# A change to a kernel

A Trainium2 kernel in raw Bass. Each change is traced through the code before it is run; then its result is given, and at the end why.

## The inputs

From the reference program:

~~~python
kernel_name = 'mk_adaln_d1_jaxref_r8_660649'
_drawn_inputs = setup_inputs
def setup_inputs(seed: int=0):
    np.random.seed(seed)
    _w = jnp.asarray
    def _L0_attn_setup():
        import jax, jax.numpy as jnp
        import numpy as np
        B, L, C = (4, 128, 128)
        H = 8
        D = C // H
        MAX_SAMPLES = 32
        HALF_S = MAX_SAMPLES // 2
        S = 2 * HALF_S + 1
        K = 64
        MAX_FREQ = 16.0
        MIN_FREQ = 1.0
        def _silu(v):
            return v * jax.nn.sigmoid(v)
        key = jax.random.key(seed)
        ks = jax.random.split(key, 6)
        x = jax.random.normal(ks[0], (B, L, C), dtype=jnp.float32)
        wave_w = jax.random.normal(ks[1], (2 * H, C), dtype=jnp.float32) * 0.02
        wave_b = jnp.zeros((2 * H,), dtype=jnp.float32)
        kernel_w = jax.random.normal(ks[2], (H * K, C), dtype=jnp.float32) * (0.1 / np.sqrt(C))
        kernel_b = jnp.zeros((H * K,), dtype=jnp.float32)
        out_w = jax.random.normal(ks[3], (C, C), dtype=jnp.float32) * (0.1 / np.sqrt(C))
        return {'x': x, 'wave_w': wave_w, 'wave_b': wave_b, 'kernel_w': kernel_w, 'kernel_b': kernel_b, 'out_w': out_w}
    _L0_attn_in = _L0_attn_setup()
    def _L0_ffn_setup():
        import jax, jax.numpy as jnp
        import numpy as np
        TOP_K = 2
        key = jax.random.key(seed)
        ks = jax.random.split(key, 5)
        B, S, H, E = (2, 128, 128, 8)
        return {'hidden_states': jax.random.normal(ks[0], (B, S, H), dtype=jnp.float32), 'router_w': jax.random.normal(ks[1], (E, H), dtype=jnp.float32) * 0.02, 'router_b': jax.random.normal(ks[2], (E,), dtype=jnp.float32) * 0.02, 'expert_w': jax.random.normal(ks[3], (E, H, H), dtype=jnp.float32) * 0.02, 'expert_b': jax.random.normal(ks[4], (E, H), dtype=jnp.float32) * 0.02}
    _L0_ffn_in = _L0_ffn_setup()
    _L0_c = _w((lambda *s: np.random.randn(*s).astype(np.float32) * 0.05)(16, 128))
    _L0_wmod = _w((lambda *s: np.random.randn(*s).astype(np.float32) * 0.05)(128, 6 * 128) * 128 ** (-0.5))
    _d = {'L0_attn_x': _L0_attn_in['x'], 'L0_attn_wave_w': _L0_attn_in['wave_w'], 'L0_attn_wave_b': _L0_attn_in['wave_b'], 'L0_attn_kernel_w': _L0_attn_in['kernel_w'], 'L0_attn_kernel_b': _L0_attn_in['kernel_b'], 'L0_attn_out_w': _L0_attn_in['out_w'], 'L0_ffn_router_w': _L0_ffn_in['router_w'], 'L0_ffn_router_b': _L0_ffn_in['router_b'], 'L0_ffn_expert_w': _L0_ffn_in['expert_w'], 'L0_ffn_expert_b': _L0_ffn_in['expert_b'], 'L0_c': _L0_c, 'L0_wmod': _L0_wmod}
    _x0 = _d['L0_attn_x']
    _d['L0_attn_x'] = jax.random.normal(jax.random.fold_in(jax.random.key(seed), 1), (16, 256, 128), dtype=_x0.dtype)
    del _x0
    return _d
def setup_inputs(seed=0):
    import zlib
    import numpy as np
    out = dict(_drawn_inputs(seed))
    spreads = {'L0_attn_wave_b': (0.0, 0.8), 'L0_attn_kernel_b': (0.0, 0.8)}
    factors = {'L0_attn_wave_w': 8.0,
     'L0_attn_kernel_w': 8.0,
     'L0_attn_out_w': 8.0,
     'L0_ffn_router_b': 2.758,
     'L0_ffn_expert_b': 8.0}
    for name, (base, spread) in spreads.items():
        noise = np.random.default_rng([zlib.crc32(name.encode()), seed]).standard_normal(out[name].shape)
        drawn = base * np.exp(spread * noise) if base else spread * noise
        out[name] = jnp.asarray(drawn.astype(out[name].dtype))
    for name, factor in factors.items():
        out[name] = (out[name] * factor).astype(out[name].dtype)
    return out
~~~

## The kernel

This version passes the check below. Parts that the changes do not touch are left out, as marked.

~~~python
from contextlib import ExitStack
import numpy as np
import concourse.bass as bass
from concourse import mybir
ALU = mybir.AluOpType
ACT = mybir.ActivationFunctionType
AX = mybir.AxisListType
F32 = mybir.dt.float32
BF16 = mybir.dt.bfloat16
I16 = mybir.dt.int16
P = 128
B, L, C = 16, 256, 128
LT = L // P
H, D = 8, 16
S, HALF = 33, 16
E = 8
EPS = 1e-5
NP = 3
NW = H * S
HG = 3
NG = -(-H // HG)
UNITS = ((0, 1),) + tuple((i, 2) for i in range(1, B - 1, 2)) + ((B - 1, 1),)
NU = len(UNITS)
BT = 2 * LT
BLK = 6
NB = -(-L // BLK)
SHIFT = (20, 28)
STAGES = ((5, 0, 21), (4, 4, 45), (3, 0, 50), (2, 0, 46), (1, 0, 44), (0, 0, 43))
NGRID = 50
WIDE = 64
ROWS = H + 1
RW = ROWS * S
MW = NB * BLK
END = 19
FREQ_MID, FREQ_T = 8.5, 7.5
PHASE = 16.0
ROUND = 12582912.0
# ... lines 38 to 52 left out
    bits = np.repeat(np.array([1 << k for k, _, _ in STAGES], np.int16), NGRID)
    c["bits"] = np.broadcast_to(bits, (P, len(STAGES) * NGRID)).copy()
    return c
PACKS = {
# ... lines 57 to 62 left out
def build(nc, t):
    ctx = ExitStack()
    with ctx:
        def sb(name, shape, dt=F32):
            return ctx.enter_context(nc.sbuf_tensor(name, shape, dt))
        def bank(name):
            return ctx.enter_context(nc.psum_tensor(name, [P, 512], F32))
        def sem(name):
            return ctx.enter_context(nc.semaphore(name))
        packs, at = {}, {}
        for pack, (rows, columns) in PACKS.items():
# ... lines 74 to 85 left out
        bits = sb("bits", [P, len(STAGES), NGRID], I16)
# ... lines 87 to 94 left out
        warm = sb("warm", [P, 512], BF16)
        cT = sb("cT", [P, B]); scT = sb("scT", [P, B])
        wmod = sb("wmod", [P, 6 * C])
        modT = sb("modT", [P, 6, B])
        gsT = sb("gsT", [P, B]); gaT = sb("gaT", [P, B])
        gar = sb("gar", [B, C]); gsr = sb("gsr", [B, C]); gaa = sb("gaa", [B, C])
        gab = sb("gab", [P, B, C])
        mhalf = sb("mhalf", [P, BT])
        x = sb("x", [P, B * LT, C])
        st1 = sb("st1", [P, BT, 6]); mv1 = sb("mv1", [P, BT, 2]); ve1 = sb("ve1", [P, BT]); rs1 = sb("rs1", [P, BT])
        mr1 = sb("mr1", [P, BT]); nm1 = sb("nm1", [P, BT])
        xn1 = sb("xn1", [P, BT, C])
        hT = sb("hT", [P, BT * P])
        hs = [sb(f"hs{i}", [P, BT, H, 2 * D]) for i in range(2)]
        T = [sb(f"T{i}", [P, BT, ROWS, WIDE]) for i in range(2)]
        th = sb("th", [P, BT, 2, H]); sums = sb("sums", [P, BT, 2])
        f = sb("f", [P, BT]); lp = sb("lp", [P, BT]); invf = sb("invf", [P, BT]); nlf = sb("nlf", [P, BT])
        u = sb("u", [P, BT, NGRID]); eI = sb("eI", [P, BT, NGRID], I16)
        sc = sb("sc", [P, BT, NB]); sf = sb("sf", [P, BT, NB]); near = sb("near", [P, BT, NB])
        mask = sb("mask", [P, len(STAGES), BT, NGRID], I16)
        lps = sb("lps", [P, BT, 2]); lpe = sb("lpe", [P, BT, 2])
        fe = sb("fe", [P, BT, 2 * END]); kap = sb("kap", [P, BT, 2, END])
        prod = sb("prod", [P, BT, 2, H, END]); endw = sb("endw", [P, BT, 2, H])
        c = sb("c", [P, BT, MW])
        AT = sb("AT", [P, BT, H, MW])
        A = [sb(f"A{i}", [P, LT, H, L]) for i in range(2)]
        aoT = sb("aoT", [P, BT * P])
        y = sb("y", [P, BT, C]); yg = sb("yg", [P, BT, C])
        st2 = sb("st2", [P, BT, 6]); mv2 = sb("mv2", [P, BT, 2]); ve2 = sb("ve2", [P, BT]); rs2 = sb("rs2", [P, BT])
        mr2 = sb("mr2", [P, BT]); nm2 = sb("nm2", [P, BT])
        xn2 = sb("xn2", [P, BT, C])
        h2T = sb("h2T", [P, BT * P])
        lg = sb("lg", [P, BT, E]); top = sb("top", [P, BT, E]); topi = sb("topi", [P, BT, E], mybir.dt.uint32)
        hit = sb("hit", [P, BT, 2, NP * E]); mk = sb("mk", [P, BT, NP * E])
        mkT = sb("mkT", [NP * E, BT * P], BF16)
        mkb = [sb(f"mkb{i}", [P, E, BT * P], BF16) for i in range(2)]
        hm = [sb(f"hm{i}", [P, E, L]) for i in range(2)]
        moeT = sb("moeT", [P, BT * P])
        scratch = nc.dram_tensor("mask_rows", (2, E, BT * P), BF16, kind="Internal").ap()
# ... lines 134 to 138 left out
        pL = bank("pL")
        d_c = sem("d_c"); d_wmod = sem("d_wmod"); d_early = sem("d_early"); d_late = sem("d_late"); d_kb = sem("d_kb")
        d_proj = sem("d_proj"); d_bits = sem("d_bits"); d_exp = sem("d_exp")
        d_x = [sem(f"d_x{i}") for i in range(NU)]
        d_gar = sem("d_gar"); d_gab = sem("d_gab")
        d_mk = sem("d_mk"); d_mkb = [sem(f"d_mkb{i}") for i in range(2)]
        d_out = sem("d_out")
        g_zero = sem("g_zero"); v_zero = sem("v_zero")
        v_kbp = sem("v_kbp"); v_ebp = sem("v_ebp"); v_modT = sem("v_modT"); v_gar = sem("v_gar")
        a_silc = sem("a_silc"); t_mod = sem("t_mod")
        v_bs1 = sem("v_bs1"); v_mv1 = sem("v_mv1"); g_ve1 = sem("g_ve1"); g_rs1 = sem("g_rs1"); a_xn1 = sem("a_xn1")
        v_bs2 = sem("v_bs2"); v_mv2 = sem("v_mv2"); g_ve2 = sem("g_ve2"); g_rs2 = sem("g_rs2"); a_xn2 = sem("a_xn2")
        g_mr1 = sem("g_mr1"); g_nm1 = sem("g_nm1"); g_mr2 = sem("g_mr2"); g_nm2 = sem("g_nm2")
        t_xT = sem("t_xT"); a_hT = sem("a_hT"); t_hb = sem("t_hb"); a_hs = sem("a_hs")
        t_row = sem("t_row"); a_row = sem("a_row"); a_th = sem("a_th")
        v_sum = sem("v_sum"); v_fp = sem("v_fp"); v_inv = sem("v_inv"); v_lin = sem("v_lin"); a_u = sem("a_u")
        v_sR = sem("v_sR"); v_eI = sem("v_eI"); v_sc = sem("v_sc"); v_sf = sem("v_sf"); v_near = sem("v_near")
        v_mask = sem("v_mask"); v_lps = sem("v_lps"); v_lpe = sem("v_lpe"); v_pe = sem("v_pe"); v_kap = sem("v_kap")
        g_v = sem("g_v"); a_abs = sem("a_abs"); a_c = sem("a_c"); g_prod = sem("g_prod")
        v_net = sem("v_net"); v_mult = sem("v_mult"); v_end = sem("v_end"); v_endw = sem("v_endw")
        t_A = sem("t_A"); a_A = sem("a_A"); t_ao = sem("t_ao"); a_ao = sem("a_ao"); t_y = sem("t_y"); a_y = sem("a_y")
        g_yg = sem("g_yg"); g_x2 = sem("g_x2")
        t_x2T = sem("t_x2T"); a_h2T = sem("a_h2T"); t_lg = sem("t_lg"); v_lg = sem("v_lg")
        v_top = sem("v_top"); v_topi = sem("v_topi"); v_hit = sem("v_hit"); v_mk = sem("v_mk")
        t_mk = sem("t_mk"); a_mk = sem("a_mk"); t_mb = sem("t_mb"); v_hm = sem("v_hm")
        t_moe = sem("t_moe"); a_moe = sem("a_moe"); t_out = sem("t_out"); v_out = sem("v_out")
        block = ctx.enter_context(nc.Block())
        N_ZERO = 6
        LAST = NU - 1
        def spread(ap, shape, axis):
            return ap.unsqueeze(axis).to_broadcast(shape)
        def run(i, lag, stage, *args):
            if 0 <= i + lag < NU:
                stage(i + lag, *args)
        def second(i, lag, stage, *args):
            if 0 <= i + lag < NU and UNITS[i + lag][1] == 2:
                stage(i + lag, *args)
        def before(n):
            return UNITS[n][0] if n < NU else B
        def tiles(n):
            return LT * UNITS[n][1]
        def of_x(n):
            return x[:, LT * before(n):LT * before(n) + tiles(n), :]
        def rows_of(name, n):
            i0, ni = UNITS[n]
            return t[name][i0:i0 + ni].rearrange("b (t p) c -> p (b t) c", p=P)
        def moe_bank(n):
            return pY if n == LAST else pE
        def scale_of(k, n, b):
            return modT[:, k, before(n) + b:before(n) + b + 1]
        def start_of(n, bt, rows, s0, s1):
            c0 = SHIFT[bt % LT]
            return T[n % 2][:, bt, rows, c0 + s0:c0 + s1]
        @block.sync
        def _(sp):
            def load_x(n):
                sp.dma_start(of_x(n), rows_of("x", n)).then_inc(d_x[n], 16)
            load_x(0)
            sp.dma_start(packs["early"][:, :], t["early"]).then_inc(d_early, 16)
            sp.dma_start(bits[:, :, :], t["bits"].rearrange("p (k j) -> p k j", j=NGRID)).then_inc(d_bits, 16)
            load_x(1)
            sp.dma_start(packs["experts"][:, :], t["experts"]).then_inc(d_exp, 16)
            sp.dma_start(packs["late"][:, :], t["late"]).then_inc(d_late, 16)
            sp.dma_start(rb[:, :], t["rb"].rearrange("(a e) -> a e", a=1).to_broadcast([P, E])).then_inc(d_late, 16)
            for n in range(2, NU):
                load_x(n)
            sp.wait_ge(v_gar, 4)
            sp.dma_start(t["mod"][:, 2, :], gar[:, :]).then_inc(d_gar, 16)
            sp.wait_ge(d_gar, 16)
            sp.dma_start(gab[:, :, :], spread(t["mod"][:, 2, :], [P, B, C], 0)).then_inc(d_gab, 16)
            def masks(n):
                if n == LAST:
                    return
                w = tiles(n) * P
                sp.wait_ge(a_mk, n + 1)
                if n >= 2:
                    sp.wait_ge(d_mkb[n % 2], 16 * (n // 2))
                sp.dma_start(scratch[n % 2][:, 0:w], mkT[0:E, 0:w]).then_inc(d_mk, 16)
                sp.wait_ge(d_mk, 16 * (n + 1))
                if n >= 2:
                    sp.wait_ge(v_hm, before(n - 1))
                sp.dma_start(mkb[n % 2][:, :, 0:w], spread(scratch[n % 2][:, 0:w], [P, E, w], 0)).then_inc(d_mkb[n % 2], 16)
            def store(n):
                sp.wait_ge(v_out, n + 1)
                sp.dma_start(rows_of("out", n), of_x(n)).then_inc(d_out, 16)
            for i in range(-2, NU + 2):
                run(i, -1, masks)
                run(i, -2, store)
            sp.wait_ge(d_out, 16 * NU)
        @block.gpsimd
        def _(pool):
            nc.gpsimd.memset(mhalf[:, :], -0.5).then_inc(g_zero, 1)
            nc.gpsimd.memset(proj[:, NW + 2 * H:RW], 0.0).then_inc(g_zero, 1)
            nc.gpsimd.memset(kbl[:, NW + 2 * H:RW], 0.0).then_inc(g_zero, 1)
            for i in range(2):
                nc.gpsimd.memset(hs[i][:, :, :, :], 0.0).then_inc(g_zero, 1)
            nc.gpsimd.memset(T[1][:, :, :, :], 0.0).then_inc(g_zero, 1)
            pool.wait_ge(g_zero, 1)
            def rstd(n, ready, mv, ve, done, rs, out, mr, half, nm, last):
                w = tiles(n)
                pool.wait_ge(ready, n + 1)
                nc.gpsimd.tensor_scalar(ve[:, 0:w], mv[:, 0:w, 1], EPS, None, ALU.add).then_inc(done, 1)
                pool.wait_ge(done, n + 1)
                nc.gpsimd.tensor_tensor(rs[:, 0:w], ve[:, 0:w], mhalf[:, 0:w], ALU.pow).then_inc(out, 1)
                pool.wait_ge(out, n + 1)
                nc.gpsimd.tensor_tensor(mr[:, 0:w], mv[:, 0:w, 0], rs[:, 0:w], ALU.mult).then_inc(half, 1)
                pool.wait_ge(half, n + 1)
                nc.gpsimd.tensor_scalar(nm[:, 0:w], mr[:, 0:w], -1.0, None, ALU.mult).then_inc(last, 1)
            def rstd1(n):
                if n > 0:
                    pool.wait_ge(a_xn1, n)
                rstd(n, v_mv1, mv1, ve1, g_ve1, rs1, g_rs1, mr1, g_mr1, nm1, g_nm1)
            def rstd2(n):
                if n > 0:
                    pool.wait_ge(a_xn2, n)
                rstd(n, v_mv2, mv2, ve2, g_ve2, rs2, g_rs2, mr2, g_mr2, nm2, g_nm2)
            def products(n):
                pool.wait_ge(v_kap, n + 1)
                pool.wait_ge(a_row, LT * before(n + 1))
                if n > 0:
                    pool.wait_ge(v_endw, n)
                for q in range(LT):
                    for side in range(2):
                        s0 = side * (S - END)
                        own = slice(q, tiles(n), LT)
                        c0 = SHIFT[q] + s0
                        ins = nc.gpsimd.tensor_tensor(
                            prod[:, own, side, :, :], T[n % 2][:, own, 0:H, c0:c0 + END],
                            spread(kap[:, own, side, :], [P, UNITS[n][1], H, END], 2), ALU.mult)
                ins.then_inc(g_prod, 1)
            def distance(n):
                w = tiles(n)
                pool.wait_ge(v_near, n + 1)
                if n > 0:
                    pool.wait_ge(v_mult, LT * before(n))
                nc.gpsimd.tensor_tensor(
                    c[:, 0:w, :].rearrange("p a (j r) -> p a j r", r=BLK),
                    spread(mrow.rearrange("p (j r) -> p j r", r=BLK), [P, w, NB, BLK], 1),
                    spread(near[:, 0:w, :], [P, w, NB, BLK], 3), ALU.subtract).then_inc(g_v, 1)
            def gated(n):
                i0, ni = UNITS[n]
                w = tiles(n)
                if n == 0:
                    pool.wait_ge(d_gab, 16)
                pool.wait_ge(a_y, n + 1)
                nc.gpsimd.tensor_tensor(
                    yg[:, 0:w, :].rearrange("p (b t) c -> p b t c", t=LT), y[:, 0:w, :].rearrange("p (b t) c -> p b t c", t=LT),
                    spread(gab[:, i0:i0 + ni, :], [P, ni, LT, C], 2), ALU.mult).then_inc(g_yg, 1)
                pool.wait_ge(g_yg, n + 1)
                nc.gpsimd.tensor_tensor(of_x(n), yg[:, 0:w, :], of_x(n), ALU.add).then_inc(g_x2, 1)
            for i in range(-2, NU + 2):
                run(i, 2, rstd1)
                run(i, -1, gated)
                run(i, -1, rstd2)
                run(i, 1, products)
                run(i, 1, distance)
        @block.scalar
        def _(act):
            act.dma_start(cT[:, :], t["cT"]).then_inc(d_c, 16)
            act.dma_start(wmod[:, :], t["wmod"]).then_inc(d_wmod, 16)
            act.dma_start(kbl[:, 0:NW], t["kbl"].to_broadcast([NP, NW])).then_inc(d_kb, 16)
            wvb = t["wvb"].rearrange("r a -> a r")
            act.dma_start(kbl[:, NW:NW + H], wvb[:, 0:H].to_broadcast([NP, H])).then_inc(d_kb, 16)
            act.dma_start(kbl[:, NW + H:NW + 2 * H], wvb[:, 32:32 + H].to_broadcast([NP, H])).then_inc(d_kb, 16)
            act.wait_ge(d_c, 16)
            nc.scalar.activation(scT[:, :], cT[:, :], ACT.Silu).then_inc(a_silc, 1)
            act.dma_start(proj[:, 0:NW], t["proj"][:, 0:NW]).then_inc(d_proj, 16)
            act.dma_start(proj[:, NW:NW + H], t["proj"][:, NW:NW + H]).then_inc(d_proj, 16)
            act.dma_start(proj[:, NW + H:NW + 2 * H], t["proj"][:, NW + 32:NW + 40]).then_inc(d_proj, 16)
            def normal(n, ready, xn, rs, nm, done):
                act.wait_ge(ready, n + 1)
                for bt in range(tiles(n)):
                    ins = nc.scalar.activation(xn[:, bt, :], of_x(n)[:, bt, :], ACT.Identity,
                                               bias=nm[:, bt:bt + 1], scale=rs[:, bt:bt + 1])
                ins.then_inc(done, 1)
            def norm1(n):
                act.wait_ge(d_x[n], 16)
                if n > 0:
                    act.wait_ge(t_xT, n)
                normal(n, g_nm1, xn1, rs1, nm1, a_xn1)
            def norm2(n):
                if n > 0:
                    act.wait_ge(t_x2T, n)
                normal(n, g_nm2, xn2, rs2, nm2, a_xn2)
            def front_hT(n):
                if n == 0:
                    act.wait_ge(v_modT, 2)
                act.wait_ge(t_xT, n + 1)
                if n > 0:
                    act.wait_ge(t_row, LT * before(n))
                    act.wait_ge(t_hb, n)
                for b in range(UNITS[n][1]):
                    nc.scalar.activation(hT[:, b * L:(b + 1) * L], pX[:, b * L:(b + 1) * L], ACT.Identity,
                                         bias=scale_of(0, n, b), scale=scale_of(1, n, b)).then_inc(a_hT, 1)
            def front_row(n):
                for bt in range(tiles(n)):
                    g = LT * before(n) + bt
                    if g == 0:
                        act.wait_ge(v_zero, 1)
                        act.wait_ge(g_zero, N_ZERO)
                    act.wait_ge(t_row, g + 1)
                    if n >= 2 and bt == 0:
                        act.wait_ge(v_mult, LT * before(n - 1))
                    nc.scalar.activation(start_of(n, bt, slice(0, ROWS), 0, S),
                                         pR[g % 2][:, 0:RW].rearrange("p (h s) -> p h s", s=S), ACT.Silu).then_inc(a_row, 1)
            def front_hs(n):
                w = tiles(n)
                act.wait_ge(t_hb, n + 1)
                if n >= 2:
                    act.wait_ge(t_ao, before(n - 1))
                dst = hs[n % 2][:, 0:w, :, :].rearrange("p t (j a) (q d) -> p (t j) (a q) d", a=2, q=2)[:, :, 0:4:3, :]
                nc.scalar.activation(dst, pX[:, 0:w * C].rearrange("p (x a d) -> p x a d", a=2, d=D), ACT.Copy).then_inc(a_hs, 1)
            def front_wave(n):
                act.wait_ge(a_row, LT * before(n + 1))
                if n > 0:
                    act.wait_ge(v_sum, n)
                for q in range(LT):
                    own = slice(q, tiles(n), LT)
                    wave = T[n % 2][:, own, H, SHIFT[q]:SHIFT[q] + 2 * H]
                    nc.scalar.activation(th[:, own, 0, :], wave[:, :, 0:H], ACT.Tanh, scale=0.5)
                    ins = nc.scalar.activation(th[:, own, 1, :], wave[:, :, H:2 * H], ACT.Tanh)
                ins.then_inc(a_th, 1)
            def front_u(n):
                if n == 0:
                    act.wait_ge(d_early, 16)
                act.wait_ge(v_lin, n + 1)
                for bt in range(tiles(n)):
                    ins = nc.scalar.activation(u[:, bt, :], xrow, ACT.Identity, bias=nlf[:, bt:bt + 1],
                                               scale=invf[:, bt:bt + 1])
                ins.then_inc(a_u, 1)
            def front_c(n):
                w = tiles(n)
                act.wait_ge(g_v, n + 1)
                nc.scalar.activation(c[:, 0:w, :], c[:, 0:w, :], ACT.Abs).then_inc(a_abs, 1)
                act.wait_ge(a_abs, n + 1)
                nc.scalar.activation(c[:, 0:w, :], c[:, 0:w, :], ACT.Relu, bias=1.0, scale=-1.0).then_inc(a_c, 1)
            def mid_A(n, b, halves=(0, 1)):
                img = before(n) + b
                if n > 0:
                    act.wait_ge(t_ao, before(n - 1) + min(b, UNITS[n - 1][1] - 1) + 1)
                for m in halves:
                    for j in range(H // 2):
                        k = 4 * m + j
                        act.wait_ge(t_A, 8 * img + k + 1)
                        nc.scalar.activation(A[b][:, m, 2 * j:2 * j + 2, :].rearrange("p h l -> p (h l)"), pT[k % 2][:, :],
                                             ACT.Copy).then_inc(a_A, 1)
            def mid_ao(n):
                w = tiles(n) * P
                act.wait_ge(t_ao, before(n + 1))
                if n > 0:
                    act.wait_ge(t_y, n)
                nc.scalar.activation(aoT[:, 0:w], pY[:, 0:w], ACT.Copy).then_inc(a_ao, 1)
            def mid_y(n):
                w = tiles(n)
                act.wait_ge(t_y, n + 1)
                if n > 0:
                    act.wait_ge(g_yg, n)
                nc.scalar.activation(y[:, 0:w, :].rearrange("p a c -> p (a c)"), pY[:, 0:w * C], ACT.Silu).then_inc(a_y, 1)
            def back_h2T(n):
                act.wait_ge(t_x2T, n + 1)
                if n > 0:
                    act.wait_ge(v_hm, before(n))
                    act.wait_ge(t_lg, n)
                for b in range(UNITS[n][1]):
                    nc.scalar.activation(h2T[:, b * L:(b + 1) * L], pX[:, b * L:(b + 1) * L], ACT.Identity,
                                         bias=scale_of(3, n, b), scale=scale_of(4, n, b)).then_inc(a_h2T, 1)
            def back_mk(n):
                w = tiles(n) * P
                act.wait_ge(t_mk, n + 1)
                if n > 0:
                    act.wait_ge(t_moe, before(n))
                    act.wait_ge(d_mk, 16 * n)
                nc.scalar.activation(mkT[:, 0:w], pL[0:NP * E, 0:w], ACT.Copy).then_inc(a_mk, 1)
            def back_moe(n):
                if n == 0:
                    act.wait_ge(v_modT, 5)
                if n > 0:
                    act.wait_ge(t_out, n)
                act.wait_ge(t_moe, before(n + 1))
                for b in range(UNITS[n][1]):
                    nc.scalar.activation(moeT[:, b * L:(b + 1) * L], moe_bank(n)[:, b * L:(b + 1) * L], ACT.Copy,
                                         scale=scale_of(5, n, b)).then_inc(a_moe, 1)
            for i in range(-2, NU + 2):
                run(i, 1, front_hT)
                second(i, -1, mid_A, 1)
                run(i, -1, mid_ao)
                run(i, -1, mid_y)
                run(i, 1, front_row)
                run(i, 1, front_wave)
                run(i, 0, front_c)
                run(i, 1, front_hs)
                run(i, 1, front_u)
                run(i, -1, norm2)
                run(i, -1, back_h2T)
                if i > LAST:
                    run(i, -1, back_mk)
                run(i, -2, back_moe)
                run(i, 0, mid_A, 0, (0,))
                if i == LAST:
                    run(i, -1, back_mk)
                run(i, 0, mid_A, 0, (1,))
                if i < LAST:
                    run(i, -1, back_mk)
                run(i, 2, norm1)
        @block.vector
        def _(dve):
            def parts_on_partitions(x_, rest, parts, sums_, out, of_part, done):
                nc.vector.tensor_copy(parts[:, 0, :], x_).then_inc(done, 1)
                dve.wait_ge(done, 1)
                nc.vector.tensor_tensor(rest, x_, parts[:, 0, :], ALU.subtract).then_inc(done, 1)
                dve.wait_ge(done, 2)
                nc.vector.tensor_copy(parts[:, 1, :], rest).then_inc(done, 1)
                dve.wait_ge(done, 3)
                nc.vector.tensor_tensor(parts[:, 2, :], rest, parts[:, 1, :], ALU.subtract).then_inc(done, 1)
                nc.vector.tensor_scalar(sums_[:, 0, :], parts[:, 0, :], of_part[:, 0:1], None, ALU.mult).then_inc(done, 1)
                dve.wait_ge(done, 5)
                nc.vector.scalar_tensor_tensor(sums_[:, 1, :], parts[:, 1, :], of_part[:, 1:2], sums_[:, 0, :],
                                               ALU.mult, ALU.add).then_inc(done, 1)
                dve.wait_ge(done, 6)
                nc.vector.scalar_tensor_tensor(out, parts[:, 2, :], of_part[:, 2:3], sums_[:, 1, :],
                                               ALU.mult, ALU.add).then_inc(done, 1)
            def start():
                nc.vector.memset(warm[:, :], 0.0).then_inc(v_zero, 1)
                nc.vector.memset(one[:, :], 1.0).then_inc(v_zero, 1)
                nc.vector.memset(T[0][:, :, :, :], 0.0).then_inc(v_zero, 1)
            def projection_parts():
                dve.wait_ge(d_early, 16)
                dve.wait_ge(d_kb, 48)
                dve.wait_ge(g_zero, 3)
                parts_on_partitions(kbl[:, :], kbr[:, :], kbs, kbt, kbp[:, :], ident[0:NP, 0:NP], v_kbp)
            def expert_parts():
                dve.wait_ge(d_exp, 16)
                parts_on_partitions(eb, ebr[:, :], ebs, ebt, ebp[:, :], pmask, v_ebp)
                nc.vector.tensor_copy(sel[:, :, :], spread(ident[0:NP * E, 0:E], [NP * E, E, P], 2)).then_inc(v_ebp, 1)
            def modulation():
                dve.wait_ge(t_mod, 1)
                nc.vector.tensor_copy(modT[:, :, :].rearrange("p k b -> p (k b)"), pR[0][:, 0:6 * B]).then_inc(v_modT, 1)
                nc.vector.tensor_copy(gar[:, :], pR[1][0:B, 0:C]).then_inc(v_gar, 1)
                dve.wait_ge(v_modT, 1)
                nc.vector.tensor_scalar(modT[:, 1:5:3, :], modT[:, 1:5:3, :], 1.0, None, ALU.add).then_inc(v_modT, 1)
            def gates():
                nc.vector.tensor_scalar(gsT[:, :], modT[:, 5, :], 0.0, 2.0, ALU.is_ge, ALU.mult)
                nc.vector.scalar_tensor_tensor(gaT[:, :], modT[:, 5, :], -1.0, modT[:, 5, :], ALU.mult, ALU.max).then_inc(v_modT, 1)
                dve.wait_ge(v_gar, 1)
                nc.vector.tensor_scalar(gsr[:, :], gar[:, :], 0.0, 2.0, ALU.is_ge, ALU.mult)
                nc.vector.scalar_tensor_tensor(gaa[:, :], gar[:, :], -1.0, gar[:, :], ALU.mult, ALU.max).then_inc(v_gar, 1)
                dve.wait_ge(v_modT, 3)
                nc.vector.tensor_scalar(gaT[:, :], gaT[:, :], 0.25, None, ALU.max).then_inc(v_modT, 1)
                dve.wait_ge(v_gar, 2)
                nc.vector.tensor_scalar(gaa[:, :], gaa[:, :], 0.25, None, ALU.max).then_inc(v_gar, 1)
                dve.wait_ge(v_modT, 4)
                nc.vector.scalar_tensor_tensor(modT[:, 5, :], gsT[:, :], -1.0, gaT[:, :], ALU.add, ALU.mult).then_inc(v_modT, 1)
                dve.wait_ge(v_gar, 3)
                nc.vector.scalar_tensor_tensor(gar[:, :], gsr[:, :], -1.0, gaa[:, :], ALU.add, ALU.mult).then_inc(v_gar, 1)
            def moments(n, st, bs, mv, done):
                for bt in range(tiles(n)):
                    ins = nc.vector.bn_stats(st[:, bt, :], of_x(n)[:, bt, :])
                ins.then_inc(bs, 1)
                dve.wait_ge(bs, n + 1)
                for bt in range(tiles(n)):
                    ins = nc.vector.bn_aggr(mv[:, bt, :], st[:, bt, :])
                ins.then_inc(done, 1)
            def stats1(n):
                dve.wait_ge(d_x[n], 16)
                if n > 0:
                    dve.wait_ge(g_mr1, n)
                moments(n, st1, v_bs1, mv1, v_mv1)
            def line(n):
                w = tiles(n)
                dve.wait_ge(a_th, n + 1)
                nc.vector.tensor_reduce(sums[:, 0:w, :], th[:, 0:w, :, :], AX.X, ALU.add).then_inc(v_sum, 1)
                dve.wait_ge(v_sum, n + 1)
                nc.vector.tensor_scalar(f[:, 0:w], sums[:, 0:w, 0], FREQ_T / H, FREQ_MID, ALU.mult, ALU.add)
                nc.vector.scalar_tensor_tensor(lp[:, 0:w], sums[:, 0:w, 1], PHASE / H, lcol[:, 0:w], ALU.mult,
                                               ALU.add).then_inc(v_fp, 1)
                dve.wait_ge(v_fp, n + 1)
                nc.vector.reciprocal(invf[:, 0:w], f[:, 0:w]).then_inc(v_inv, 1)
                dve.wait_ge(v_inv, n + 1)
                nc.vector.scalar_tensor_tensor(nlf[:, 0:w], lp[:, 0:w], -1.0, invf[:, 0:w], ALU.mult, ALU.mult).then_inc(v_lin, 1)
            def ends_of(n):
                w = tiles(n)
                nc.vector.tensor_tensor(lps[:, 0:w, :], spread(lp[:, 0:w], [P, w, 2], 2), spread(sign, [P, w, 2], 1),
                                        ALU.mult).then_inc(v_lps, 1)
                nc.vector.tensor_tensor(fe[:, 0:w, :], spread(f[:, 0:w], [P, w, 2 * END], 2),
                                        spread(ends, [P, w, 2 * END], 1), ALU.mult)
                dve.wait_ge(v_lps, n + 1)
                nc.vector.tensor_tensor(lpe[:, 0:w, :], lps[:, 0:w, :], spread(edge, [P, w, 2], 1), ALU.add).then_inc(v_lpe, 1)
                dve.wait_ge(v_lpe, n + 1)
                both = fe[:, 0:w, :].rearrange("p a (e s) -> p a e s", e=2)
                nc.vector.tensor_tensor(both, both,
                                        spread(lpe[:, 0:w, :], [P, w, 2, END], 3), ALU.add).then_inc(v_pe, 1)
                dve.wait_ge(v_pe, n + 1)
                if n > 0:
                    dve.wait_ge(g_prod, n)
                nc.vector.tensor_scalar(kap[:, 0:w, :, :], both, 0.0, 1.0, ALU.max, ALU.min).then_inc(v_kap, 1)
            def grid(n):
                w = tiles(n)
                nk = len(STAGES)
                dve.wait_ge(a_u, n + 1)
                nc.vector.tensor_scalar(u[:, 0:w, :], u[:, 0:w, :], ROUND, None, ALU.add).then_inc(v_sR, 1)
                dve.wait_ge(v_sR, n + 1)
                nc.vector.scalar_tensor_tensor(eI[:, 0:w, :], u[:, 0:w, :], ROUND, jcol[:, 0:w, :], ALU.subtract,
                                               ALU.add).then_inc(v_eI, 1)
                nc.vector.tensor_scalar(sc[:, 0:w, :], u[:, 0:w, 0:NB], ROUND, -float(HALF), ALU.subtract, ALU.max).then_inc(v_sc, 1)
                dve.wait_ge(v_eI, n + 1)
                nc.vector.tensor_tensor(mask[:, :, 0:w, :], spread(eI[:, 0:w, :], [P, nk, w, NGRID], 1),
                                        spread(bits[:, :, :], [P, nk, w, NGRID], 2), ALU.bitwise_and).then_inc(v_mask, 1)
                dve.wait_ge(v_sc, n + 1)
                nc.vector.scalar_tensor_tensor(sf[:, 0:w, :], sc[:, 0:w, :], float(HALF), spread(f[:, 0:w], [P, w, NB], 2),
                                               ALU.min, ALU.mult).then_inc(v_sf, 1)
                dve.wait_ge(v_sf, n + 1)
                if n > 0:
                    dve.wait_ge(g_v, n)
                nc.vector.tensor_tensor(near[:, 0:w, :], sf[:, 0:w, :], spread(lp[:, 0:w], [P, w, NB], 2),
                                        ALU.add).then_inc(v_near, 1)
            def network(n, stages):
                for k in stages:
# ... lines 556 to 563 left out
                    nc.vector.copy_predicated(rows[:, :, :, j0:j1],
                                              spread(mask[:, k, 0:w, j0:j1], [P, w, H, j1 - j0], 2),
                                              rows[:, :, :, j0 + (1 << bit):j1 + (1 << bit)]).then_inc(v_net, 1)
            def sum_ends(n):
                w = tiles(n)
                dve.wait_ge(g_prod, n + 1)
                nc.vector.tensor_reduce(endw[:, 0:w, :, :], prod[:, 0:w, :, :, :], AX.X, ALU.add).then_inc(v_endw, 1)
            def spread_out(n, b):
                img = before(n) + b
# ... lines 573 to 577 left out
                for bt in range(2 * b, 2 * b + 2):
                    nc.vector.tensor_tensor(
                        AT[:, bt, :, :].rearrange("p h (j r) -> p h j r", r=BLK),
                        spread(T[n % 2][:, bt, 0:H, 0:NB], [P, H, NB, BLK], 3),
                        spread(c[:, bt, :].rearrange("p (j r) -> p j r", r=BLK), [P, H, NB, BLK], 1),
                        ALU.mult).then_inc(v_mult, 1)
                dve.wait_ge(v_mult, LT * (img + 1))
                dve.wait_ge(v_endw, n + 1)
                own = slice(2 * b, 2 * b + 2)
                nc.vector.tensor_copy(AT[:, own, :, 0:L:L - 1].rearrange("p t h e -> p t e h"),
                                      endw[:, own, :, :]).then_inc(v_end, 1)
            def stats2(n):
                dve.wait_ge(g_x2, n + 1)
                if n > 0:
                    dve.wait_ge(g_mr2, n)
                moments(n, st2, v_bs2, mv2, v_mv2)
            def route(n):
                w = tiles(n)
                if n == 0:
                    dve.wait_ge(d_late, 32)
                dve.wait_ge(t_lg, n + 1)
                nc.vector.tensor_tensor(lg[:, 0:w, :], pL[:, 0:w * E].rearrange("p (a e) -> p a e", e=E),
                                        spread(rb[:, :], [P, w, E], 1), ALU.add).then_inc(v_lg, 1)
                dve.wait_ge(v_lg, n + 1)
                for bt in range(w):
                    ins = nc.vector.max(top[:, bt, :], lg[:, bt, :])
                ins.then_inc(v_top, 1)
                dve.wait_ge(v_top, n + 1)
                for bt in range(w):
                    ins = nc.vector.max_index(topi[:, bt, :], top[:, bt, :], lg[:, bt, :])
                ins.then_inc(v_topi, 1)
                dve.wait_ge(v_topi, n + 1)
                nc.vector.tensor_tensor(hit[:, 0:w, :, :], spread(spread(erow, [P, 2, NP * E], 1), [P, w, 2, NP * E], 1),
                                        spread(topi[:, 0:w, 0:2], [P, w, 2, NP * E], 3), ALU.is_equal).then_inc(v_hit, 1)
                dve.wait_ge(v_hit, n + 1)
                if n > 0:
                    dve.wait_ge(t_mk, n)
                nc.vector.tensor_tensor(mk[:, 0:w, :], hit[:, 0:w, 0, :], hit[:, 0:w, 1, :], ALU.add).then_inc(v_mk, 1)
            def masked(n, b):
                dve.wait_ge(a_h2T, before(n) + b + 1)
# ... lines 618 to 620 left out
                if n == LAST:
                    for k, src in enumerate((pT[0], pT[1], pR[0], pR[1])):
                        dve.wait_ge(t_mb, k + 1)
                        nc.vector.tensor_tensor(hm[b][:, 2 * k:2 * k + 2, :], src[:, :].rearrange("p (e l) -> p e l", e=2),
                                                spread(own, [P, 2, L], 1), ALU.mult).then_inc(v_hm, 1)
                    return
                if b == 0:
                    dve.wait_ge(d_mkb[n % 2], 16 * (n // 2 + 1))
                nc.vector.tensor_tensor(hm[b][:, :, :], mkb[n % 2][:, :, b * L:(b + 1) * L],
                                        spread(own, [P, E, L], 1), ALU.mult).then_inc(v_hm, 1)
            def total(n):
                dve.wait_ge(t_out, n + 1)
                nc.vector.tensor_tensor(of_x(n), moe_bank(n)[:, 0:tiles(n) * C].rearrange("p (a c) -> p a c", c=C),
                                        of_x(n),
                                        ALU.add).then_inc(v_out, 1)
            start()
            for i in range(-2, NU + 2):
                run(i, 0, network, range(0, 2))
                run(i, 2, stats1)
                if i == -2:
                    projection_parts()
                    modulation()
                    gates()
                run(i, 0, sum_ends)
                run(i, -2, masked, 0)
                run(i, 0, network, range(2, 4))
                if i > LAST:
                    run(i, -1, stats2)
                second(i, -2, masked, 1)
                run(i, 0, network, range(4, 6))
                if i <= LAST:
                    run(i, -1, stats2)
                run(i, 1, line)
                run(i, 1, ends_of)
                run(i, 0, spread_out, 0)
                run(i, 1, grid)
                run(i, -1, route)
                second(i, 0, spread_out, 1)
                run(i, -2, total)
                if i == 0:
                    expert_parts()
        @block.tensor
        def _(pe):
            mm = nc.tensor.matmul
            def warm_up(count):
                for _ in range(count):
                    mm(pE[:, :], warm[:, 0:P], warm[:, :], start=True, stop=True)
# ... lines 668 to 675 left out
            def front_xT(n):
                pe.wait_ge(a_xn1, n + 1)
                if n > 0:
                    pe.wait_ge(a_hs, n)
                if n > 2:
                    pe.wait_ge(a_h2T, before(n - 2))
                for bt in range(tiles(n)):
                    ins = nc.tensor.transpose(pX[:, bt * P:(bt + 1) * P], xn1[:, bt, :], ident)
                ins.then_inc(t_xT, 1)
            def front_row(n):
                for bt in range(tiles(n)):
# ... lines 687 to 701 left out
            def front_hb(n):
                pe.wait_ge(a_hT, before(n + 1))
                for bt in range(tiles(n)):
                    ins = nc.tensor.transpose(pX[:, bt * P:(bt + 1) * P], hT[:, bt * P:(bt + 1) * P], ident)
                ins.then_inc(t_hb, 1)
# ... lines 707 to 734 left out
            def mid_y(n):
                pe.wait_ge(a_ao, n + 1)
                for bt in range(tiles(n)):
                    ins = mm(pY[:, bt * C:(bt + 1) * C], aoT[:, bt * P:(bt + 1) * P], owT, start=True, stop=True)
                ins.then_inc(t_y, 1)
            def back_x2T(n):
                pe.wait_ge(a_xn2, n + 1)
                pe.wait_ge(a_hs, min(n + 3, NU))
                if n > 0:
                    pe.wait_ge(a_h2T, before(n))
                for bt in range(tiles(n)):
                    ins = nc.tensor.transpose(pX[:, bt * P:(bt + 1) * P], xn2[:, bt, :], ident)
                ins.then_inc(t_x2T, 1)
            def back_logits(n):
                if n == 0:
                    pe.wait_ge(d_late, 32)
                pe.wait_ge(a_h2T, before(n + 1))
                if n > 0:
                    pe.wait_ge(a_mk, n)
                for bt in range(tiles(n)):
                    ins = mm(pL[:, bt * E:(bt + 1) * E], h2T[:, bt * P:(bt + 1) * P], rwT, start=True, stop=True)
                ins.then_inc(t_lg, 1)
            def back_mk(n):
                pe.wait_ge(v_mk, n + 1)
                for bt in range(tiles(n)):
                    ins = nc.tensor.transpose(pL[0:NP * E, bt * P:(bt + 1) * P], mk[:, bt, :], ident)
                ins.then_inc(t_mk, 1)
            def back_mb(n):
                pe.wait_ge(a_mk, n + 1)
                pe.wait_ge(v_ebp, 8)
                for k, dst in enumerate((pT[0], pT[1], pR[0], pR[1])):
                    for q in range(2):
                        ins = mm(dst[:, q * L:(q + 1) * L], sel[:, 2 * k + q, :], mkT[:, 0:L], start=True, stop=True)
                    ins.then_inc(t_mb, 1)
# ... lines 769 to 787 left out
            def back_out(n):
                pe.wait_ge(a_moe, before(n + 1))
                for bt in range(tiles(n)):
                    ins = nc.tensor.transpose(moe_bank(n)[:, bt * P:(bt + 1) * P], moeT[:, bt * P:(bt + 1) * P], ident)
                ins.then_inc(t_out, 1)
# ... lines 793 to 821 left out
def kernel(L0_attn_x, L0_attn_wave_w, L0_attn_wave_b, L0_attn_kernel_w, L0_attn_kernel_b, L0_attn_out_w,
# ... lines 823 to 826 left out
    K = L0_attn_kernel_w.shape[0] // H
# ... lines 828 to 842 left out
    arrays["eb"] = a(np.tile(np.asarray(L0_ffn_expert_b), (NP, 1)))
    arrays["cT"] = a(np.asarray(L0_c).T)
    arrays["wmod"] = a(L0_wmod)
    for pack, (rows, columns) in PACKS.items():
# ... lines 847 to 849 left out
    for name, v in arrays.items():
        v = a(v)
        feed[f"in_{name}"] = v
        t[name] = nc.dram_tensor(f"in_{name}", v.shape, mybir.dt.from_np(v.dtype), kind="ExternalInput").ap()
    t["mod"] = nc.dram_tensor("mod_rows", (B, 6, C), F32, kind="Internal").ap()
    t["weights"] = nc.dram_tensor("weights", (NW, L), F32, kind="Internal").ap()
    t["out"] = nc.dram_tensor("out_0", (B, L, C), F32, kind="ExternalOutput").ap()
# ... lines 857 to 860 left out
~~~

## The check

Each version is built for the chip and then run in the instruction-level simulator with its race detector on. The run must end, and the outputs must be finite and agree with the reference within bounds. A version can fail by a data race, a semaphore race, a deadlock, NaN or inf, wrong values, a read of memory that it has not written, or a refusal by the build. The simulator fills memory that was never written with NaN and refuses most reads of bytes that still belong to an earlier tile.

## Change 1, to the kernel above

~~~diff
--- before.py
+++ after.py
@@ -101,8 +101,8 @@
         gab = sb("gab", [P, B, C])
         mhalf = sb("mhalf", [P, BT])
         x = sb("x", [P, B * LT, C])
-        st1 = sb("st1", [P, BT, 6]); mv1 = sb("mv1", [P, BT, 2]); ve1 = sb("ve1", [P, BT]); rs1 = sb("rs1", [P, BT])
-        mr1 = sb("mr1", [P, BT]); nm1 = sb("nm1", [P, BT])
+        sum1 = sb("sum1", [P, BT]); sq1 = sb("sq1", [P, BT]); ve1 = sb("ve1", [P, BT]); rs1 = sb("rs1", [P, BT])
+        mu1 = sb("mu1", [P, BT]); nm1 = sb("nm1", [P, BT])
         xn1 = sb("xn1", [P, BT, C])
         hT = sb("hT", [P, BT * P])
         hs = [sb(f"hs{i}", [P, BT, H, 2 * D]) for i in range(2)]
@@ -120,8 +120,8 @@
         A = [sb(f"A{i}", [P, LT, H, L]) for i in range(2)]
         aoT = sb("aoT", [P, BT * P])
         y = sb("y", [P, BT, C]); yg = sb("yg", [P, BT, C])
-        st2 = sb("st2", [P, BT, 6]); mv2 = sb("mv2", [P, BT, 2]); ve2 = sb("ve2", [P, BT]); rs2 = sb("rs2", [P, BT])
-        mr2 = sb("mr2", [P, BT]); nm2 = sb("nm2", [P, BT])
+        sum2 = sb("sum2", [P, BT]); sq2 = sb("sq2", [P, BT]); ve2 = sb("ve2", [P, BT]); rs2 = sb("rs2", [P, BT])
+        mu2 = sb("mu2", [P, BT]); nm2 = sb("nm2", [P, BT])
         xn2 = sb("xn2", [P, BT, C])
         h2T = sb("h2T", [P, BT * P])
         lg = sb("lg", [P, BT, E]); top = sb("top", [P, BT, E]); topi = sb("topi", [P, BT, E], mybir.dt.uint32)
@@ -146,9 +146,9 @@
         g_zero = sem("g_zero"); v_zero = sem("v_zero")
         v_kbp = sem("v_kbp"); v_ebp = sem("v_ebp"); v_modT = sem("v_modT"); v_gar = sem("v_gar")
         a_silc = sem("a_silc"); t_mod = sem("t_mod")
-        v_bs1 = sem("v_bs1"); v_mv1 = sem("v_mv1"); g_ve1 = sem("g_ve1"); g_rs1 = sem("g_rs1"); a_xn1 = sem("a_xn1")
-        v_bs2 = sem("v_bs2"); v_mv2 = sem("v_mv2"); g_ve2 = sem("g_ve2"); g_rs2 = sem("g_rs2"); a_xn2 = sem("a_xn2")
-        g_mr1 = sem("g_mr1"); g_nm1 = sem("g_nm1"); g_mr2 = sem("g_mr2"); g_nm2 = sem("g_nm2")
+        a_sum1 = sem("a_sum1"); a_mu1 = sem("a_mu1"); a_sq1 = sem("a_sq1"); g_ve1 = sem("g_ve1"); g_rs1 = sem("g_rs1"); a_xn1 = sem("a_xn1")
+        a_sum2 = sem("a_sum2"); a_mu2 = sem("a_mu2"); a_sq2 = sem("a_sq2"); g_ve2 = sem("g_ve2"); g_rs2 = sem("g_rs2"); a_xn2 = sem("a_xn2")
+        g_nm1 = sem("g_nm1"); g_nm2 = sem("g_nm2")
         t_xT = sem("t_xT"); a_hT = sem("a_hT"); t_hb = sem("t_hb"); a_hs = sem("a_hs")
         t_row = sem("t_row"); a_row = sem("a_row"); a_th = sem("a_th")
         v_sum = sem("v_sum"); v_fp = sem("v_fp"); v_inv = sem("v_inv"); v_lin = sem("v_lin"); a_u = sem("a_u")
@@ -234,24 +234,22 @@
                 nc.gpsimd.memset(hs[i][:, :, :, :], 0.0).then_inc(g_zero, 1)
             nc.gpsimd.memset(T[1][:, :, :, :], 0.0).then_inc(g_zero, 1)
             pool.wait_ge(g_zero, 1)
-            def rstd(n, ready, mv, ve, done, rs, out, mr, half, nm, last):
+            def rstd(n, ready, sq, ve, done, rs, out, mu, nm, last):
                 w = tiles(n)
                 pool.wait_ge(ready, n + 1)
-                nc.gpsimd.tensor_scalar(ve[:, 0:w], mv[:, 0:w, 1], EPS, None, ALU.add).then_inc(done, 1)
+                nc.gpsimd.tensor_scalar(ve[:, 0:w], sq[:, 0:w], 1.0 / C, EPS, ALU.mult, ALU.add).then_inc(done, 1)
                 pool.wait_ge(done, n + 1)
                 nc.gpsimd.tensor_tensor(rs[:, 0:w], ve[:, 0:w], mhalf[:, 0:w], ALU.pow).then_inc(out, 1)
                 pool.wait_ge(out, n + 1)
-                nc.gpsimd.tensor_tensor(mr[:, 0:w], mv[:, 0:w, 0], rs[:, 0:w], ALU.mult).then_inc(half, 1)
-                pool.wait_ge(half, n + 1)
-                nc.gpsimd.tensor_scalar(nm[:, 0:w], mr[:, 0:w], -1.0, None, ALU.mult).then_inc(last, 1)
+                nc.gpsimd.tensor_tensor(nm[:, 0:w], mu[:, 0:w], rs[:, 0:w], ALU.mult).then_inc(last, 1)
             def rstd1(n):
                 if n > 0:
                     pool.wait_ge(a_xn1, n)
-                rstd(n, v_mv1, mv1, ve1, g_ve1, rs1, g_rs1, mr1, g_mr1, nm1, g_nm1)
+                rstd(n, a_sq1, sq1, ve1, g_ve1, rs1, g_rs1, mu1, nm1, g_nm1)
             def rstd2(n):
                 if n > 0:
                     pool.wait_ge(a_xn2, n)
-                rstd(n, v_mv2, mv2, ve2, g_ve2, rs2, g_rs2, mr2, g_mr2, nm2, g_nm2)
+                rstd(n, a_sq2, sq2, ve2, g_ve2, rs2, g_rs2, mu2, nm2, g_nm2)
             def products(n):
                 pool.wait_ge(v_kap, n + 1)
                 pool.wait_ge(a_row, LT * before(n + 1))
@@ -305,6 +303,30 @@
             act.dma_start(proj[:, 0:NW], t["proj"][:, 0:NW]).then_inc(d_proj, 16)
             act.dma_start(proj[:, NW:NW + H], t["proj"][:, NW:NW + H]).then_inc(d_proj, 16)
             act.dma_start(proj[:, NW + H:NW + 2 * H], t["proj"][:, NW + 32:NW + 40]).then_inc(d_proj, 16)
+            def moments(n, rows, junk, total, summed, mu, meant, sq, done):
+                w = tiles(n)
+                for bt in range(w):
+                    ins = nc.scalar.activation(junk[:, bt, :], rows[:, bt, :], ACT.Copy, accum_out=total[:, bt:bt + 1])
+                ins.then_inc(summed, 1)
+                act.wait_ge(summed, n + 1)
+                nc.scalar.activation(mu[:, 0:w], total[:, 0:w], ACT.Copy, scale=-1.0 / C).then_inc(meant, 1)
+                act.wait_ge(meant, n + 1)
+                for bt in range(w):
+                    ins = nc.scalar.activation(junk[:, bt, :], rows[:, bt, :], ACT.Square, bias=mu[:, bt:bt + 1],
+                                               accum_out=sq[:, bt:bt + 1])
+                ins.then_inc(done, 1)
+            def stats1(n):
+                act.wait_ge(d_x[n], 16)
+                if n > 0:
+                    act.wait_ge(t_xT, n)
+                    act.wait_ge(g_nm1, n)
+                moments(n, of_x(n), xn1, sum1, a_sum1, mu1, a_mu1, sq1, a_sq1)
+            def stats2(n):
+                act.wait_ge(g_x2, n + 1)
+                if n > 0:
+                    act.wait_ge(t_x2T, n)
+                    act.wait_ge(g_nm2, n)
+                moments(n, of_x(n), xn2, sum2, a_sum2, mu2, a_mu2, sq2, a_sq2)
             def normal(n, ready, xn, rs, nm, done):
                 act.wait_ge(ready, n + 1)
                 for bt in range(tiles(n)):
@@ -312,13 +334,8 @@
                                                bias=nm[:, bt:bt + 1], scale=rs[:, bt:bt + 1])
                 ins.then_inc(done, 1)
             def norm1(n):
-                act.wait_ge(d_x[n], 16)
-                if n > 0:
-                    act.wait_ge(t_xT, n)
                 normal(n, g_nm1, xn1, rs1, nm1, a_xn1)
             def norm2(n):
-                if n > 0:
-                    act.wait_ge(t_x2T, n)
                 normal(n, g_nm2, xn2, rs2, nm2, a_xn2)
             def front_hT(n):
                 if n == 0:
@@ -425,8 +442,9 @@
                 run(i, -1, mid_y)
                 run(i, 1, front_row)
                 run(i, 1, front_wave)
+                run(i, 1, front_hs)
+                run(i, -1, stats2)
                 run(i, 0, front_c)
-                run(i, 1, front_hs)
                 run(i, 1, front_u)
                 run(i, -1, norm2)
                 run(i, -1, back_h2T)
@@ -439,6 +457,7 @@
                 run(i, 0, mid_A, 0, (1,))
                 if i < LAST:
                     run(i, -1, back_mk)
+                run(i, 2, stats1)
                 run(i, 2, norm1)
         @block.vector
         def _(dve):
@@ -490,19 +509,6 @@
                 nc.vector.scalar_tensor_tensor(modT[:, 5, :], gsT[:, :], -1.0, gaT[:, :], ALU.add, ALU.mult).then_inc(v_modT, 1)
                 dve.wait_ge(v_gar, 3)
                 nc.vector.scalar_tensor_tensor(gar[:, :], gsr[:, :], -1.0, gaa[:, :], ALU.add, ALU.mult).then_inc(v_gar, 1)
-            def moments(n, st, bs, mv, done):
-                for bt in range(tiles(n)):
-                    ins = nc.vector.bn_stats(st[:, bt, :], of_x(n)[:, bt, :])
-                ins.then_inc(bs, 1)
-                dve.wait_ge(bs, n + 1)
-                for bt in range(tiles(n)):
-                    ins = nc.vector.bn_aggr(mv[:, bt, :], st[:, bt, :])
-                ins.then_inc(done, 1)
-            def stats1(n):
-                dve.wait_ge(d_x[n], 16)
-                if n > 0:
-                    dve.wait_ge(g_mr1, n)
-                moments(n, st1, v_bs1, mv1, v_mv1)
             def line(n):
                 w = tiles(n)
                 dve.wait_ge(a_th, n + 1)
@@ -586,11 +592,6 @@
                 own = slice(2 * b, 2 * b + 2)
                 nc.vector.tensor_copy(AT[:, own, :, 0:L:L - 1].rearrange("p t h e -> p t e h"),
                                       endw[:, own, :, :]).then_inc(v_end, 1)
-            def stats2(n):
-                dve.wait_ge(g_x2, n + 1)
-                if n > 0:
-                    dve.wait_ge(g_mr2, n)
-                moments(n, st2, v_bs2, mv2, v_mv2)
             def route(n):
                 w = tiles(n)
                 if n == 0:
@@ -636,7 +637,6 @@
             start()
             for i in range(-2, NU + 2):
                 run(i, 0, network, range(0, 2))
-                run(i, 2, stats1)
                 if i == -2:
                     projection_parts()
                     modulation()
@@ -644,12 +644,8 @@
                 run(i, 0, sum_ends)
                 run(i, -2, masked, 0)
                 run(i, 0, network, range(2, 4))
-                if i > LAST:
-                    run(i, -1, stats2)
                 second(i, -2, masked, 1)
                 run(i, 0, network, range(4, 6))
-                if i <= LAST:
-                    run(i, -1, stats2)
                 run(i, 1, line)
                 run(i, 1, ends_of)
                 run(i, 0, spread_out, 0)
~~~

### Trace

1. The diff, in order.
- Buffers: `st1/mv1/mr1` and `st2/mv2/mr2` go. `sum1/sq1/mu1` and `sum2/sq2/mu2` come, each [P, BT] F32.
- Semaphores: `v_bs*`, `v_mv*`, `g_mr*` go. `a_sum*`, `a_mu*`, `a_sq*` come.
- GpSimd `rstd`: reads `sq` and `mu`, has one step fewer, and waits on `a_sq1` or `a_sq2`.
- ScalarE: new `moments`, `stats1`, `stats2`. `norm1` and `norm2` lose their waits to the stats functions.
- ScalarE loop: `front_hs` moves ahead of `front_c`, `stats2` (lag -1) goes after `front_hs`, and `stats1` (lag 2) goes before `norm1` at the end.
- VectorE: `moments`, `stats1`, `stats2` and their calls go.
- The GpSimd loop order is not in the diff.

2. Names and first writes. `sum1` is written by the Copy with `accum_out=total[:, bt:bt + 1]`. `mu1` is written by the Copy with `scale=-1.0 / C`, and `sq1` by the Square with `accum_out`. GpSimd reads `sq1` after `a_sq1 >= n + 1`. It reads `mu1`, written before the Square that carries that increment and waited for by `act.wait_ge(meant, n + 1)`. All columns 0:w are written under these names first. Nothing left reads `mv1` or `mr1` in the printed lines.

3. Operand legality. The accumulator output, scale and per-partition bias are features of the activation instruction, as the Trainium skill's ScalarE page says. All operands are F32 SBUF tiles. GpSimd's `tensor_scalar` takes two immediates and touches no PSUM. This closes.

4. Arithmetic. `mu` holds -mean. Square(x + mu) summed, times 1/C, plus EPS gives var + eps. `rs` is its power -0.5. `nm = mu * rs` equals -mean*rstd, matching the old `mr * -1.0`. The values agree.

5. Is `junk` a hazard? The Copy writes `xn1[:, bt, :]` and then the Square rewrites it. Between them stand `act.wait_ge(summed, n + 1)` and the wait on `meant`. `ins` of the last tile carries the increment, and the skill gives ScalarE's queue as strict FIFO. `norm1` rewrites `xn1` only after `g_nm1 >= n + 1`, which follows `a_sq1`. The previous unit's transposes read `xn1`, and `act.wait_ge(t_xT, n)` in `stats1` covers them, so that moved wait still comes before the first overwrite. `stats2` has the same shape with `t_x2T`.

6. Reuse of `mu1`, `sum1`, `sq1`. `stats1(n)` waits `g_nm1 >= n`. That increment sits on GpSimd's `nm` instruction of unit n-1, the last reader of `mu1`, and follows the `ve` instruction, the reader of `sq1`. `sum1` is read by the mean Copy, and `meant` was waited for in unit n-1. Closed.

7. Waits lost with the VectorE block. `stats1` waited on `d_x[n]` and `stats2` on `g_x2`. The later VectorE user of x is `total`, which waits `t_out >= n + 1`; that is reached through `a_moe`, `h2T`, `a_xn2` and now `a_sq2`, and so through `g_x2`. GpSimd's `gated` reads x after `rstd1` waited for `a_sq1`, which follows `d_x[n]`. Order holds.

8. Can the new waits form a cycle? Statistics now come from ScalarE, while GpSimd still runs, per iteration, `run(i, 2, rstd1)`, then `run(i, -1, gated)`, then `run(i, -1, rstd2)`, `products`, `distance`. First trips:
- i = -2: ScalarE runs `stats1(0)`, making `a_sq1` 1, then `norm1(0)` waits `g_nm1 >= 1`. GpSimd `rstd1(0)` waits `a_sq1 >= 1` and supplies it. No cycle.
- i = -1: ScalarE runs the front of unit 0 up to `front_u(0)`, which needs `v_lin >= 1` from VectorE's `line(0)`, and that needs only `a_th`. At the end `stats1(1)` makes `a_sq1` 2. GpSimd is held in `rstd1(1)` until then, and then runs `products(0)` and `distance(0)`. ScalarE's `front_c(-1)` does not exist, so nothing on ScalarE needs them yet.
- i = 0: `front_c(0)` waits `g_v >= 1`, which is GpSimd's `distance(0)` from its iteration -1. GpSimd has been released for it by `a_sq1` = 2. `stats2(-1)` does not exist. The end of the iteration runs `stats1(2)`, so `a_sq1` becomes 3.

9. i = 1 is the first trip with `stats2`. ScalarE reaches `mid_y(0)`, which increments `a_y` to 1, then the front of unit 2, then `stats2(0)`: `act.wait_ge(g_x2, n + 1)`, that is `g_x2 >= 1`. The only increment of `g_x2` is in `gated(0)` on GpSimd, in GpSimd's iteration 1.

In that iteration GpSimd first executes `rstd1(3)`: `pool.wait_ge(a_xn1, 3)`, met after `norm1(2)`, then `pool.wait_ge(ready, n + 1)`, that is `a_sq1 >= 4`. `a_sq1` is 3. The fourth increment is in `stats1(3)`, placed by `run(i, 2, stats1)` at the end of ScalarE's iteration 1, after `stats2(0)`.

So ScalarE waits in `stats2(0)` for `gated(0)`. `gated(0)` stands behind `rstd1(3)` on GpSimd's stream, which waits for `stats1(3)`, and that stands behind `stats2(0)` on ScalarE's stream.

10. Does anything break the ring? `run` skips a stage only outside 0..NU-1. `UNITS` has 1 + 7 + 1 = 9 entries, so unit 3 exists. No other printed instruction increments `a_sq1` or `g_x2`. Each engine executes its own stream's waits in order, so GpSimd cannot pass the `a_sq1` wait to reach `gated(0)`. In the earlier code `v_mv1` came from VectorE's `stats1(i+2)`, issued early in its iteration with no dependence on `gated(i-1)`, so the same GpSimd order was harmless.

11. The moved `front_hs`: it waits `t_hb >= n + 1` and, from unit 2, `t_ao >= before(n - 1)`. At i = 1 that is `t_ao >= 1`, from unit 0's attention, which `mid_ao(0)` earlier in the same iteration already waited for. It adds no fault before the ring. Parts of `front_row`, `mid_A`, `mid_attend` and `network` are left out, but they cannot undo the ring, as the two waits and their only increments are printed.

12. Weighing. Steps 2 to 7 found no race, no unwritten read and no wrong value. Step 9 gives a wait cycle between ScalarE and GpSimd at iteration 1, with no dependence on timing, before any output is stored. The forecast is that the run stops with ScalarE at `g_x2 >= 1` and GpSimd at `a_sq1 >= 4`, a deadlock.

Verdict before the run: it deadlocks (chance of passing: 2 in 100).

### Result

The version failed with a data race.

~~~text
RaceCondition: Single-core race (core 0)
READ(bits) without proper synchronization with prior op WRITE(bits) that updates d_bits to 16, but this READ only waited on d_bits >= 0. The prior op is SDMA packets on HWDGE queue of SP (qSPDynamicHW) engines 0,1,2,3,4,5,6,7,8,9,10,11,12,13,14,15 (#2 on engine 0).
Prior Instruction I-54 :  SP DMACopy out=[dt.int16@bits_set:[[300, 128], [1, 300]]] in=[dt.int16@in_bits_set:[[300, 128], [1, 300]]] queue=qSPDynamicHW mode=Copy oob_is_err=True cce_op=AluOpType.bypass single_packet=False ant_dge_precooked=True  update:S[d_bits]+=16
Current Instruction I-1489 : DVE TensorTensor wait:S[v_eI]>=1 out=[dt.int16@mask_set:[[1200, 128], [200, 6], [1, 100]]] in=[dt.int16@eI_set:[[200, 128], [0, 6], [1, 100]], dt.int16@bits_set:[[300, 128], [50, 6], [0, 2], [1, 50]]] op=AluOpType.bitwise_and  update:S[v_mask]++1
~~~

## Trying a fix

DVE's `bitwise_and` in `grid(0)` reads `bits` without any wait on `d_bits`. SP issues the `bits` load before `load_x(1)` on its queue, so DVE's old `stats1(1)`, waiting on `d_x[1]`, covered it before `grid(0)`. The change deletes that DVE call. ScalarE's `stats1(1)` comes after `front_u(0)`, so `a_u` does not carry that ordering, and `d_x[0]` and `d_early` belong to earlier loads. `grid(0)` must wait for `d_bits` to reach 16; a wait at the reader needs no help from another load. Step 9's ring also stands, further on: `rstd1(3)` precedes `gated(0)` on GpSimd, while `stats2(0)` precedes `stats1(3)` on ScalarE. Running `gated` and `rstd2` before `rstd1` opens it and keeps ScalarE's new order.

~~~diff
--- before.py
+++ after.py
@@ -286,7 +286,7 @@
                 nc.gpsimd.tensor_tensor(of_x(n), yg[:, 0:w, :], of_x(n), ALU.add).then_inc(g_x2, 1)
             for i in range(-2, NU + 2):
-                run(i, 2, rstd1)
                 run(i, -1, gated)
                 run(i, -1, rstd2)
+                run(i, 2, rstd1)
                 run(i, 1, products)
                 run(i, 1, distance)
@@ -541,4 +541,6 @@
                 w = tiles(n)
                 nk = len(STAGES)
+                if n == 0:
+                    dve.wait_ge(d_bits, 16)
                 dve.wait_ge(a_u, n + 1)
                 nc.vector.tensor_scalar(u[:, 0:w, :], u[:, 0:w, :], ROUND, None, ALU.add).then_inc(v_sR, 1)
~~~

The `bits` load depends on nothing, so its wait ends and orders the only printed read. `gated(i-1)` needs `a_y`, and `rstd2(i-1)` needs `a_sq2`; ScalarE gives both before `stats1(i+2)`. `products` and `distance` still follow `rstd1`, and serve the next iteration. The remaining risks are an ordering in a left-out line that leaned on DVE's deleted waits, or a left-out TensorE order that closes another ring. Both look less likely than a pass. Chance of passing: 82 in 100.

The patched version passed the check.

The run confirms that the patched version ends with no race reported and right outputs; it was not run on a chip. The patch cures the fault: the `d_bits` wait orders the read of `bits` itself. Neither hunk was tested alone, so that the reordering was needed rests on the code. The reordering holds back nothing that could have run sooner in the changed kernel: ScalarE reaches `stats1(i+2)` only after `norm2(i-1)`, which already waits for `rstd2(i-1)`.

## Why change 1 failed

In the DMA page of the Trainium skill, a semaphore increment lands only after every earlier write from that SDMA engine. Both loads span 128 partitions, so 16 engines each, and the full count of the later load implied that `bits` had landed.

A chip has no ordering here either: the mask could use unlanded bits.

The ring's rule is that each engine meets its waits in program order, so a wait must not stand ahead of work that its own increment needs.

The trace in hindsight. Step 7 went wrong: "`stats1` waited on `d_x[n]` and `stats2` on `g_x2`" was followed for x alone. It was assumed that a wait protects only the buffer its semaphore is named for. Searching for `d_bits` shows one increment and no printed wait.

Step 12's "no race" is therefore false. Its claim that the ring is what ends the run is false too: `grid(0)` is in VectorE's iteration -1, before the ring at i = 1.

The ring of steps 8 to 10 holds on recount. No run reached it, since the race stopped the check first. The patched version lacks it, because `run(i, -1, gated)` now precedes `run(i, 2, rstd1)`.

To carry over. When a change takes a DMA wait off an engine, list every earlier load on that same queue which the engine, or an engine that waits on it, reads without a wait on that load's own semaphore; the removed wait may have been its only cover.
